# A change to a kernel

A Trainium2 kernel in raw Bass. Each change is traced through the code before it is run; then its result is given, and at the end why.

## The inputs

From the reference program:

~~~python
kernel_name = 'mk_adaln_ffn_d1_seqx_r2_1dd338'
~~~

The reference program's inputs, by name, type and shape:

~~~text
x: float32 [4, 1024, 512]
cond_512: float32 [4, 256]
L0_cond_W: float32 [1536, 512]
L0_cond_b: float32 [512]
L0_ffn_w1: float32 [2048, 512]
L0_ffn_b1: float32 [2048]
L0_ffn_w2: float32 [512, 2048]
L0_ffn_b2: float32 [512]
~~~

## The kernel

This version passes the check below. Parts that the changes do not touch are left out, as marked.

~~~python
from contextlib import ExitStack
import concourse.bass as bass
from concourse import mybir
ALU = mybir.AluOpType
ACT = mybir.ActivationFunctionType
AX = mybir.AxisListType
F32 = mybir.dt.float32
F32R = mybir.dt.float32r
F16 = mybir.dt.float16
I32 = mybir.dt.int32
I16 = mybir.dt.int16
I8 = mybir.dt.int8
U8 = mybir.dt.uint8
P = 128
TB = 512
# ... lines 16 to 21 stand in the diff
    B, S, D = x.shape
    C = cond.shape[1]
    F = w1.shape[0]
    T = B * S
    NB = T // TB
    KD = D // P
    FT = F // P
    TJ = TB // P
    KC = 2 * KD
    CK = C // P
    Q = P // 4
    SLOTS = NB // 2
    FQ = FT // 4
    WC = 4 * D
    HALF = TB // 2
    HB = FT * TB
# ... lines 38 to 42 left out
    x_blocks = x.rearrange("b s d -> (b s) d").rearrange("(n j p) d -> n p j d", p=P, j=TJ)
    x_squares = x.rearrange("b s d -> (b s) d").rearrange("(n q i) (c e) -> n c i q e", q=TQ, i=R, c=CG)
    out_blocks = out.rearrange("b s d -> (b s) d").rearrange("(n j p) d -> n p j d", p=P, j=TJ)
    cw_turned = cond_w.rearrange("(g p k) o -> g p k o", p=P, k=KD)
# ... lines 47 to 53 stand in the diff
            return stack.enter_context(nc.sbuf_tensor(name, shape, dt))
        def sem(name):
            return ctx.enter_context(nc.semaphore(name))
# ... lines 57 to 64 left out
        bias1 = sb("bias1", [P, KD, B])
        bias1_inv = sb("bias1_inv", [P, KD, B])
# ... lines 67 to 69 left out
        s_in_inv = sb("s_in_inv", [P, 1])
# ... lines 71 to 78 stand in the diff
        qb1 = sb("qb1", [P, FT])
# ... lines 80 to 84 left out
        s_h_inv = sb("s_h_inv", [P, 1])
# ... lines 86 to 92 stand in the diff
        pool_q = sb("pool_q", [P, 2 * WC])
        with ExitStack() as first:
            x_in = sb("x_in", [P, 2, TJ * D], F32, first)
            x_hi = sb("x_hi", [P, 2, KD, TB], F32R, first)
# ... lines 97 to 99 left out
        hidden = sb("hidden", [P, SLOTS * HB])
        raw = hidden[:, 2 * HB:4 * HB]
# ... lines 102 to 104 left out
        w_steps = pool_r[:, 3 * KD * D:3 * KD * D + WC // 4].bitcast(I8)
        w_h = [pool_r[:, 3 * KD * D + WC // 4:3 * KD * D + WC // 4 + WC // 2].bitcast(F16),
                pool_r[:, WC // 2:WC].bitcast(F16)]
        rows = pool_r[:, 15 * WC // 4:4 * WC]
        cond_rows = rows[0:B, 0:C].rearrange("b (k p) -> b k p", k=CK)
        condb_rows = rows[0:KD, C:C + P]
# ... lines 111 to 117 stand in the diff
        WS = [quarters[:, i] for i in range(4)]
        def x_quarters(m):
# ... lines 120 to 126 stand in the diff
        PAIRS = [(2, 2, 3), (4, 0, 1), (6, 2, 3)]
        last_tiles_at = [(n, ft) for f in (2, 1) for ft in (FG - f, FT - f) for n in (NB - 2, NB - 1)]
# ... lines 129 to 140 stand in the diff
        R1, R2, R5 = (bank[0], bank[3], bank[6]), (bank[1], bank[4]), (bank[2], bank[5], bank[7])
        x0_landed = [sem(f"x0_landed{j}") for j in range(TJ)]
# ... lines 143 to 151 left out
        dve_step = sem("dve_step")
# ... lines 153 to 163 left out
        w_h_ready = sem("w_h_ready")
        w_turned = [sem("w_turned0"), sem("w_turned1")]
# ... lines 166 to 168 left out
        bias_done = sem("bias_done")
# ... lines 170 to 172 left out
        last_peaked = sem("last_peaked")
# ... lines 174 to 188 stand in the diff
        p_done = {i: sem(f"p{i}_done") for i in (1, 2, 3, 4, 5, 6, 7)}
# ... lines 190 to 196 left out
        h_done = sem("h_done")
        h_taken = sem("h_taken")
        spilled = [sem("spilled0"), sem("spilled1")]
# ... lines 200 to 212 stand in the diff
                      R2[g % 2]]
# ... lines 214 to 219 stand in the diff
            def load_x(n, par):
# ... lines 221 to 223 left out
            def load_chunk(c):
                landed = w_landed[c % 2] if c < NB - 1 else last_w_landed
                if c < KD:
                    sp.dma_start(w_rows[c].rearrange("p (j d) -> p j d", j=4), w1_chunks[c]).then_inc(landed, 16)
                else:
                    sp.dma_start(w_rows[c], w2_chunks[c - KD]).then_inc(landed, 16)
            for j in range(TJ):
                sp.dma_start(x_in[:, 0, j * D:(j + 1) * D], x_blocks[0, :, j, :]).then_inc(x0_landed[j], 16)
            for k in range(1, KD):
                sp.dma_start(cw_in[:, k, :], cw_turned[0, :, k, :]).then_inc(cw_landed[k], 16)
# ... lines 234 to 240 stand in the diff
                    dst = w1_t[:, 4 * c:4 * c + 4, :, :].rearrange("p f k q -> p (f k) q")
                else:
                    dst = w2_t[:, :, (c - KD) * P:(c - KD + 1) * P]
                sp.dma_start_transpose(dst, w_hs[c]).then_inc(w_turned[c % 2], 16)
# ... lines 245 to 248 left out
            for n in range(1, NB - 1):
# ... lines 250 to 260 left out
                if n < NB - 2:
                    sp.wait_ge(w_steps_ready, 4 * n)
# ... lines 263 to 275 stand in the diff
            for n in range(2):
# ... lines 277 to 282 stand in the diff
                sp.wait_ge(c11_taken, 4 * (half + 1))
# ... lines 284 to 290 left out
            def load_xres(i):
                sp.dma_start(x_res[:, i * WC:(i + 1) * WC].rearrange("p (j d) -> p j d", d=D), x_blocks[i + SLOTS]
                             ).then_inc(xres_landed[i % 2], 16)
            sp.wait_ge(p_done[4], 2 * FG)
            load_xres(0)
            sp.wait_ge(xres_landed[0], 16)
            load_xres(2)
            sp.wait_ge(h_done, 2 * FT + 8)
            load_xres(1)
            sp.wait_ge(xres_landed[1], 16)
# ... lines 301 to 337 stand in the diff
        @block.gpsimd
        def _(pool):
            pool.memset(ident[:, :], 0.0).then_inc(zeroed, 1)
            pool.memset(ident_h[:, :], 0.0).then_inc(zeroed, 1)
            pool.wait_ge(zeroed, 2)
# ... lines 343 to 353 stand in the diff
                ins.then_inc(pool_step, 1)
                pool.wait_ge(pool_step, done[0])
            def sum_w(f):
                at = slice(2 * f, 2 * f + 2)
                step(pool.tensor_tensor(WS[0][:, at], W21[:, at], W22[:, at], ALU.add))
                step(pool.tensor_tensor(WS[1][:, at], WS[0][:, at], W11[:, at], ALU.subtract))
                pool.tensor_tensor(WS[2][:, at], W11[:, at], W21[:, at], ALU.subtract).then_inc(ws_ready, 1)
                pool.tensor_tensor(WS[3][:, at], W12[:, at], WS[1][:, at], ALU.subtract).then_inc(ws_ready, 1)
# ... lines 362 to 368 left out
            for par in range(2):
                pool.wait_ge(w_turned[par], 16 * KD // 2)
            pool.wait_ge(w_steps_ready, 4 * (NB - 1))
            pool.wait_ge(act_q_ready, 1)
            sum_w(0)
            sum_w(1)
            pool.wait_ge(act_q_ready, 3)
            pool.wait_ge(first_act_ready, KD + 1)
# ... lines 377 to 392 stand in the diff
            def keep_warm(products, moving, free_bank):
# ... lines 394 to 403 left out
            def relation(n, ot):
                pe.wait_ge(rel_taken, KD * (n - 1) + ot + 1)
                for k in range(KD):
                    if ot == 0:
                        pe.wait_ge(lo_ready, KD * n + k + 1)
                    for w, v in ((cw_hi, x_hi), (cw_hi, x_lo), (cw_lo, x_hi)):
                        mm = product(n, k, ot, w, v)
                mm.then_inc(rel_done, 1)
            keep_warm(26, ident_h[:, :], REL[0])
            for j in range(TJ):
                pe.wait_ge(x0_landed[j], 16)
                for k in range(KD):
                    mm = turned_by_pe(j, k)
# ... lines 417 to 495 left out
            for k in range(1, KD):
                pe.wait_ge(first_act_ready, k + 2)
                for ft in range(BANKS):
                    mm = pe.matmul(bank[ft][:, :], w1_t[:, ft, k, :], act_q[:, k * TB:(k + 1) * TB],
# ... lines 500 to 504 left out
            pe.wait_ge(act_q_ready, 1)
            for ft in range(FT):
                product1(1, ft)
            def part(i, G, w, v, to, start=False):
                for k in range(HK):
                    mm = pe.matmul(to[:, :], w[:, G % FG, k, :], v[:, k * TB:(k + 1) * TB],
                                   start=(start and k == 0), stop=(k == HK - 1),
                                   skip_group_check=not start)
                mm.then_inc(p_done[i], 1)
            def old_tile(b):
                return BANKS + FT + BANKS + b + 1
# ... lines 516 to 528 stand in the diff
                    pe.wait_ge(c21_taken, G - 2)
                part(1, G, W11, x11, R1[G % 3], start=True)
            def part2(G):
                _, _, x21, _ = x_quarters(PAIRS[G // FG][0])
# ... lines 533 to 537 left out
            def part5(G):
                pe.wait_ge(xs_ready, G // FG + 1)
# ... lines 540 to 569 left out
            def plain_tile(n, ft, to):
                for k in range(KD):
                    mm = pe.matmul(to[:, :], w1_t[:, ft, k, :], act_q[:, (n * KD + k) * TB:(n * KD + k + 1) * TB],
# ... lines 573 to 595 left out
            pe.wait_ge(c12_taken, GROUPS)
            for par in range(2):
                pe.wait_ge(w_turned[par], 16 * NB // 2)
            keep_warm(6, w2_t[:, 0, :], R5[0])
# ... lines 600 to 638 stand in the diff
            def take_hi(n, k):
                act.wait_ge(x_turned, KD * n + k + 1)
                act.activation(x_hi[:, n % 2, k, :], XT[k][:, :] if n == 0 else x_t[:, k, :],
                               ACT.Copy, accum_out=xsum[:, n * KD + k:n * KD + k + 1]).then_inc(hi_ready, 1)
            def round_w(c):
                act.wait_ge(winv_ready, c + 1)
                act.wait_ge(w_h_ready, c)
                for j in range(4):
                    t = 0 if c >= KD else j
                    act.activation(w_steps[:, j * D:(j + 1) * D], w_rows[c][:, j * D:(j + 1) * D], ACT.Copy,
                                   scale=winv[:, c % 2 + c // (NB - 1), t:t + 1]).then_inc(w_steps_ready, 1)
            def cast_w(c):
                act.wait_ge(w_steps_ready, 4 * (c + 1))
                if c == NB - 1:
# ... lines 653 to 659 stand in the diff
            act.dma_start(b1_rows, b1.rearrange("(k p) -> k p", p=P)).then_inc(rows_landed, 16)
            for k in range(KD):
                act.wait_ge(cw_landed[k], 16)
                act.activation(cw_hi[:, k, :], cw_in[:, k, :], ACT.Copy).then_inc(cw_hi_ready, 1)
# ... lines 664 to 674 left out
            act.activation(raw[:, (NB * KD - 1) * TB:NB * KD * TB], REL[KD - 1][:, :], ACT.Copy).then_inc(last_taken, 1)
# ... lines 676 to 696 stand in the diff
                act.wait_ge(p_done[1], G + 1)
                act.activation(hidden_tile(PAIRS[G // FG][1], G % FG), R1[G % 3][:, :], ACT.Identity,
                               bias=qb1[:, G % FG:G % FG + 1]).then_inc(p1_kept, 1)
            def keep_x(G):
                act.wait_ge(p_done[6], G + 1)
                act.activation(hidden_tile(PAIRS[G // FG][2], G % FG), R1[G % 3][:, :], ACT.Identity,
                               bias=qb1[:, G % FG:G % FG + 1]).then_inc(x_kept, 1)
            def keep5(G):
# ... lines 705 to 711 stand in the diff
                    for par in range(2):
                        act.wait_ge(spilled[par], 16 + 16 * FQ * (G // FG))
                if G >= 1:
                    keep_x(G - 1)
# ... lines 716 to 751 stand in the diff
            def step(ins):
                done[0] += 1
                ins.then_inc(dve_step, 1)
                dve.wait_ge(dve_step, done[0])
            def mark(ins):
                done[0] += 1
                ins.then_inc(dve_step, 1)
                return done[0]
# ... lines 760 to 778 left out
            def scale_w(n):
                w2_rows = n >= KD
                cols = 1 if w2_rows else 4
# ... lines 782 to 788 left out
                step(dve.tensor_scalar(wmax[:, par, 0:cols], wmax[:, par, 0:cols], EPS, 1.0 / 127.0,
                                       ALU.max, ALU.mult))
# ... lines 791 to 798 stand in the diff
                dve.wait_ge(cols_turned, 1)
# ... lines 800 to 838 left out
            dve.wait_ge(bias_done, 1)
            dve.tensor_copy(bias_parts, XT[0][:, :]).then_inc(parts_ready, 1)
            take_relation(n, 0)
            scale_w(NB - 1)
            take_relation(n, 1)
# ... lines 844 to 850 stand in the diff
                                        condb_col[:, k:k + 1], None, ALU.add)
            step(ins)
# ... lines 853 to 858 left out
            def scale_of(count, scale, inverse, ready):
                dve.wait_ge(top_spread, count)
                all_tops = XT[0][:, 0:P]
                step(dve.tensor_scalar(all_tops, all_tops, 1.0 / 255.0, EPS / 255.0, ALU.mult, ALU.max,
# ... lines 863 to 868 stand in the diff
            scale_of(1, s_in, s_in_inv, s_in_known)
# ... lines 870 to 879 stand in the diff
                if i == 1:
                    dve.tensor_scalar(bias1_inv[:, :, :], bias1[:, :, :], s_in_inv[:, 0:1], None, ALU.mult
                                      ).then_inc(s_in_ready, 1)
            def rounded(value, as_int, kept):
                step(dve.tensor_copy(as_int, value))
                step(dve.tensor_scalar(kept, value, -INT_EDGE, INT_EDGE, ALU.max, ALU.min))
                step(dve.tensor_tensor(value, value, kept, ALU.subtract))
                step(dve.tensor_tensor(value, value, as_int, ALU.add))
            step(dve.tensor_scalar(s1[:, :], sw1[:, :], s_in[:, 0:1], None, ALU.mult))
# ... lines 889 to 914 stand in the diff
                                         accum_out=hmax[:, ft:ft + 1]).then_inc(taken, 1)
            def take11(G):
                dve.wait_ge(p_done[2], G + 1)
                dve.wait_ge(p1_kept, G + 1)
                add_tile(PAIRS[G // FG][1], G % FG, R2[G % 2], c11_taken)
            def take12(G):
                dve.wait_ge(p_done[3], G + 1)
                dve.wait_ge(x_kept, G + 1)
                add_tile(PAIRS[G // FG][2], G % FG, R5[G % 3], c12_taken)
            def take22(G):
                dve.wait_ge(p_done[7], G + 1)
                dve.wait_ge(p5_kept, G + 1)
                add_tile(PAIRS[G // FG][2], FG + G % FG, R1[G % 3], c22_taken)
            def take21(G):
# ... lines 929 to 935 stand in the diff
                        dve.wait_ge(spilled[par], 16 + 16 * FQ * (G // FG))
# ... lines 937 to 941 left out
                if G >= FG:
                    dve.wait_ge(c12_taken, G - FG + 1)
                take11(G)
                if G >= 1:
                    if G > FG:
                        dve.wait_ge(c21_taken, G - FG)
# ... lines 948 to 951 left out
            for i, (n, ft, y_bank) in enumerate(last_tiles):
# ... lines 953 to 962 left out
                if i == 7:
                    dve.wait_ge(h_taken, BANKS + 2 * FT + 7)
                    dve.wait_ge(c12_taken, GROUPS)
                    dve.wait_ge(c21_taken, GROUPS)
                    step(dve.tensor_tensor(htop[:, :], hmax[:, :], s1[:, :], ALU.mult))
                    step(dve.tensor_reduce(col[:, :], htop[:, :], AX.X, ALU.max))
                dve.wait_ge(h_done, 2 * FT + i + 1)
                if i % 2 == 1:
                    dve.wait_ge(h_taken, BANKS + 2 * FT + i)
                take_tile((n - SLOTS) * HB + ft * TB, y_bank, ft, h_taken)
            dve.wait_ge(h_taken, BANKS + 2 * FT + 8)
            dve.tensor_scalar(col[:, :], hmax[:, FT - 1:FT], s1[:, FT - 1:FT], col[:, 0:1], ALU.mult, ALU.max
# ... lines 975 to 1053 stand in the diff
    import numpy as _np
    import concourse.bacc as _bacc
# ... lines 1056 to 1068 left out
~~~

## The check

Each version is built for the chip and then run in the instruction-level simulator with its race detector on. The run must end, and the outputs must be finite and agree with the reference within bounds. A version can fail by a data race, a semaphore race, a deadlock, NaN or inf, wrong values, a read of memory that it has not written, or a refusal by the build. The simulator fills memory that was never written with NaN and refuses most reads of bytes that still belong to an earlier tile. The race detector takes semaphore waits and drains, with what follows from them, as order. Queue order serves between TensorE's matmuls and transposes, except in the row-tile case below; on another engine it does not order a compute instruction's write after an earlier compute instruction's read, whatever the distance. It also counts as data races, when nothing orders them, two engines on one PSUM bank and 32-partition quadrant, reads included; two matmuls from different row tiles of one tiling mode into one bank and quadrant; and two Pool instructions in which different Q7 cores both read or both write the same 16 partitions, the cores being counted from each operand's start partition. A wait on an engine's compute instruction covers its earlier compute instructions. Most reads of SBUF or PSUM bytes last written under another tensor's name are refused, padding included.

## Change 1, to the kernel above

~~~diff
--- before.py
+++ after.py
@@ -16,6 +16,8 @@
 EPS = 1e-8
 LOWEST = -3.0e38
 INT_EDGE = 2.0 ** 31
+OFFSET = 1024.0
+OFFSET_PAIR = 2.0 ** 73 * (1.0 + 25600.0 / 2 ** 23)
 BANKS = 8
 CONDB_AT, B1_AT = 64, 128
 def adaln_quantized_ffn(nc, x, cond, cond_w, cond_b, w1, b1, w2, b2, out):
@@ -47,7 +49,7 @@
     cw_rows = cond_w.rearrange("(k p) o -> p k o", p=P)
     w1_chunks = w1.rearrange("(c j p) d -> c p j d", p=P, j=4)
     w2_chunks = w2.rearrange("(c p) f -> c p f", p=P)
-    end_rows = nc.dram_tensor("end_rows", [2 * D], F32, kind="Internal").ap()
+    end_rows = nc.dram_tensor("end_rows", [3 * D], F32, kind="Internal").ap()
     spill = nc.dram_tensor("hidden_spill", [SLOTS, P, HB], F32, kind="Internal").ap()
     with ExitStack() as ctx:
         def sb(name, shape, dt=F32, stack=ctx):
@@ -71,8 +73,10 @@
         wmax = sb("wmax", [P, 2, 4])
         winv = sb("winv", [P, 3, 4])
         sw1 = sb("sw1", [P, FT])
-        ends = sb("ends", [P, 2, KD])
-        sw2, b2_units = ends[:, 0, :], ends[:, 1, :]
+        ends = sb("ends", [P, 3, KD])
+        sw2, b2_units, off2 = ends[:, 0, :], ends[:, 1, :], ends[:, 2, :]
+        w1_sum = sb("w1_sum", [P, FT])
+        w2_sum = sb("w2_sum", [P, KD])
         sw2_inv = sb("sw2_inv", [P, KD])
         s1 = sb("s1", [P, FT])
         s1_inv = sb("s1_inv", [P, FT])
@@ -86,7 +90,7 @@
         s_quant = sb("s_quant", [P, FT])
         ends_b = sb("ends_b", [P, 2 * D])
         s2_b, b2_b = ends_b[:, 0:D], ends_b[:, D:2 * D]
-        steps = sb("steps", [P, 2, 4, TB], I16)
+        steps = sb("steps", [P, 2, 4, TB], F16)
         w1_t = sb("w1_t", [P, FT, KD, P], F16)
         w2_t = sb("w2_t", [P, FT, D], F16)
         pool_r = sb("pool_r", [P, NB * 1024])
@@ -111,7 +115,7 @@
         b1_rows = rows[0:FT, C + P:C + 2 * P]
         bias_in = rows[:, 0:(KD + CK) * Q].rearrange("p (k q) -> p k q", q=Q)
         act_q = pool_r[:, :].bitcast(F16)
-        act_i = pool_r[:, :].bitcast(I16)
+        act_low = pool_r[:, :].bitcast(U8).rearrange("p (e two) -> p e two", two=2)[:, :, 0]
         FG, HK = FT // 2, KD // 2
         quarters = pool_q[:, :].bitcast(F16).rearrange("p (s f k q) -> p s f k q", s=4, f=FG, k=HK)
         W11, W12, W21, W22 = (w1_t[:, f * FG:(f + 1) * FG, k * HK:(k + 1) * HK, :] for f in range(2) for k in range(2))
@@ -120,7 +124,7 @@
             halves = act_q[:, m * KD * TB:(m + 2) * KD * TB].rearrange("p (n h c) -> p n h c", n=2, h=2)
             return halves[:, 0, 0], halves[:, 1, 0], halves[:, 0, 1], halves[:, 1, 1]
         QT = HK * TB
-        steps_h = steps[:, :, :, :].bitcast(F16).rearrange("p a b t -> p (a b t)")
+        steps_h = steps[:, :, :, :].rearrange("p a b t -> p (a b t)")
         XS = [[act_q[:, 3 * KD * TB:3 * KD * TB + QT]] + [steps_h[:, i * QT:(i + 1) * QT] for i in range(1, 4)],
               [act_q[:, i * QT:(i + 1) * QT] for i in range(4)],
               [act_q[:, (4 + i) * QT:(5 + i) * QT] for i in range(4)]]
@@ -129,12 +133,15 @@
         GROUPS = FG * len(PAIRS) - 2
         x_res = pool_r
         w_in = pool_q[:, :].rearrange("p (b c) -> p b c", b=2)
-        hid_q = [w1_t[:, :, :, :].rearrange("p f k q -> p f (k q)"),
-                 pool_q[:, :].bitcast(F16).rearrange("p (f t) -> p f t", t=TB)]
+        hid_q = [pool_q[:, :].bitcast(F16).rearrange("p (f t) -> p f t", t=TB),
+                 w1_t[:, :, :, :].rearrange("p f k q -> p f (k q)")]
+        hid_words = [pool_q[:, :], w1_t[:, :, :, :].rearrange("p f k q -> p (f k q)").bitcast(F32)]
+        hid_low = [words.bitcast(U8).rearrange("p (f t two) -> p f t two", t=TB, two=2)[:, :, :, 0]
+                   for words in hid_words]
         bias_parts = steps[:, 0, 0:2, :].bitcast(F32).rearrange("p a b -> p (a b)")
+        off2_b = bias_parts
         w_rows = [w_in[:, c % 2, :] for c in range(NB - 1)] + [x_in[:, 0, :]]
         w_hs = [w_h[c % 2] for c in range(NB - 1)] + [x_in[:, 1, WC // 2:WC].bitcast(F16)]
-        steps_u8 = steps[:, :, :, :].bitcast(U8).rearrange("p a b t -> p (a b t)")
         bank = [ctx.enter_context(nc.psum_tensor(f"bank{i}", [P, 512], F32)) for i in range(BANKS)]
         XT = bank[0:4]
         REL = bank[4:8]
@@ -174,15 +181,16 @@
         last_taken = sem("last_taken")
         s_in_known = sem("s_in_known")
         s_in_ready = sem("s_in_ready")
-        act_steps_ready = sem("act_steps_ready")
         qb_ready = sem("qb_ready")
         first_act_ready = sem("first_act_ready")
         s_h_ready = sem("s_h_ready")
+        act_filled = sem("act_filled")
+        hid_filled = sem("hid_filled")
+        consts_ready = sem("consts_ready")
         act_q_ready = sem("act_q_ready")
         ends_ready = sem("ends_ready")
         ends_out = sem("ends_out")
         ends_landed = sem("ends_landed")
-        act_q_late = sem("act_q_late")
         ws_ready = sem("ws_ready")
         xs_ready = sem("xs_ready")
         pool_step = sem("pool_step")
@@ -200,13 +208,10 @@
         reloaded = [sem("reloaded0"), sem("reloaded1")]
         xres_landed = [sem("xres_landed0"), sem("xres_landed1")]
         s_quant_ready = sem("s_quant_ready")
-        steps_ready = sem("steps_ready")
-        first_steps_ready = sem("first_steps_ready")
         first_hid_ready = sem("first_hid_ready")
         hid_ready = sem("hid_ready")
         y_done = sem("y_done")
         y_taken = sem("y_taken")
-        sums_ready = sem("sums_ready")
         stored = [sem("stored0"), sem("stored1")]
         g = GROUPS
         last_banks = [R1[g % 3], R2[g % 2], R5[g % 3], R2[(g - 1) % 2], R1[(g - 2) % 3], R5[(g - 2) % 3], R1[g % 3],
@@ -214,6 +219,8 @@
         last_tiles = [(n, ft, to) for (n, ft), to in zip(last_tiles_at, last_banks)]
         last_pieces = [(j, bank[TJ + j], slice(0, D)) for j in range(TJ - 1)]
         last_pieces += [(TJ - 1, bank[BANKS - 1], slice(0, D // 2)), (TJ - 1, bank[0], slice(D // 2, D))]
+        def tiles_to(n):
+            return n * FT - 1 if n else -1
         block = ctx.enter_context(nc.Block())
         @block.sync
         def _(sp):
@@ -234,7 +241,6 @@
             load_x(1, 1)
             for par in range(2):
                 sp.sem_inc(spilled[par], 16)
-                sp.sem_inc(reloaded[par], 16)
             def turn_w(c):
                 sp.wait_ge(w_h_ready, c + 1)
                 if c < KD:
@@ -263,13 +269,8 @@
                     load_chunk(n + 1)
                 turn_w(n - 1)
             turn_w(NB - 2)
-            sp.wait_ge(ends_ready, 1)
-            sp.dma_start(end_rows.rearrange("(h c p) -> p h c", p=P, h=2), ends[:, :, :],
-                         allow_slow_non_contiguous=True).then_inc(ends_out, 16)
             sp.wait_ge(w_turned[1], 16 * (NB // 2 - 1))
             turn_w(NB - 1)
-            sp.wait_ge(ends_out, 16)
-            sp.dma_start(ends_b[:, :], end_rows.partition_broadcast(P)).then_inc(ends_landed, 16)
             def spill_quarter(n, q):
                 sp.dma_start(spill[n, :, q * 4 * TB:(q + 1) * 4 * TB],
                              hidden[:, n * HB + q * 4 * TB:n * HB + (q + 1) * 4 * TB]).then_inc(spilled[n % 2], 16)
@@ -277,6 +278,14 @@
                 for q in range(FQ):
                     sp.wait_ge(h_taken, BANKS + FT * n + 4 * (q + 1))
                     spill_quarter(n, q)
+                    if n == 0 and q == 1:
+                        sp.wait_ge(ends_ready, 1)
+                        sp.dma_start(end_rows.rearrange("(h c p) -> p h c", p=P, h=3), ends[:, :, :],
+                                     allow_slow_non_contiguous=True).then_inc(ends_out, 16)
+                    if n == 1 and q == 0:
+                        sp.wait_ge(ends_out, 16)
+                        sp.dma_start(ends_b[:, :], end_rows[0:2 * D].partition_broadcast(P)).then_inc(ends_landed, 16)
+                        sp.dma_start(off2_b, end_rows[2 * D:3 * D].partition_broadcast(P)).then_inc(ends_landed, 16)
             for par in range(2):
                 sp.wait_ge(spilled[par], 16 + 16 * FQ)
             for half in range(2):
@@ -301,37 +310,33 @@
             load_xres(3)
             for par in range(2):
                 sp.wait_ge(spilled[par], 16 + 16 * FQ * SLOTS // 2)
-            def reload(n, it, par):
-                sp.wait_ge(reloaded[par], 16 + 16 * FQ * it)
+            def reload(n):
                 for q in range(FQ):
-                    sp.wait_ge(hid_ready, 2 + FQ * n + q + 1)
-                    sp.dma_start(
-                        hidden[:, bass.ds(n * HB + q * 4 * TB, 4 * TB)],
-                        spill[bass.ds(n, 1), :, q * 4 * TB:(q + 1) * 4 * TB].rearrange("a p c -> (a p) c")
-                    ).then_inc(reloaded[par], 16)
-            def store(n, slot, blk, par):
-                sp.wait_ge(y_taken, 2 + n + 1)
-                sp.dma_start(out_blocks[bass.ds(blk, 1), :, :, :].rearrange("a p j d -> (a p) j d"),
-                             x_res[:, bass.ds(slot * WC, WC)].rearrange("p (j d) -> p j d", d=D)
-                             ).then_inc(stored[par], 16)
-            with sp.Fori(0, SLOTS // 2) as it:
-                for par in range(2):
-                    reload(2 * it + par, it, par)
-                for par in range(2):
-                    n = 2 * it + par
-                    store(n, n, n + SLOTS, par)
-                    sp.wait_ge(stored[par], 16 * (it + 1))
-                    sp.wait_ge(xres_landed[par], 16 * (SLOTS // 2 + it))
-                    sp.dma_start(x_res[:, bass.ds(n * WC, WC)].rearrange("p (j d) -> p j d", d=D),
-                                 x_blocks[bass.ds(n, 1), :, :, :].rearrange("a p j d -> (a p) j d")
-                                 ).then_inc(xres_landed[par], 16)
-            for n in range(SLOTS - 1):
-                store(n + SLOTS, n, n, n % 2)
-            n = SLOTS - 1
+                    sp.wait_ge(hid_ready, tiles_to(n) + 4 * (q + 1))
+                    sp.dma_start(hidden[:, n * HB + q * 4 * TB:n * HB + (q + 1) * 4 * TB],
+                                 spill[n, :, q * 4 * TB:(q + 1) * 4 * TB]).then_inc(reloaded[n % 2], 16)
+            def store(n):
+                slot = n % SLOTS
+                sp.wait_ge(y_taken, TJ * (n + 1))
+                sp.dma_start(out_blocks[(n + SLOTS) % NB],
+                             x_res[:, slot * WC:(slot + 1) * WC].rearrange("p (j d) -> p j d", d=D)
+                             ).then_inc(stored[n % 2], 16)
+            sp.wait_ge(first_hid_ready, 2)
+            reload(0)
+            for n in range(SLOTS):
+                if n < SLOTS - 1:
+                    reload(n + 1)
+                store(n)
+                sp.wait_ge(stored[n % 2], 16 * (n // 2 + 1))
+                sp.wait_ge(xres_landed[n % 2], 16 * (SLOTS // 2 + n // 2))
+                sp.dma_start(x_res[:, n * WC:(n + 1) * WC].rearrange("p (j d) -> p j d", d=D), x_blocks[n]
+                             ).then_inc(xres_landed[n % 2], 16)
+            for n in range(SLOTS, NB - 1):
+                store(n)
             for i, (j, _, cols) in enumerate(last_pieces):
-                sp.wait_ge(y_taken, 2 + NB - 1 + i + 1)
-                sp.dma_start(out_blocks[n, :, j, cols],
-                             x_res[:, n * WC + j * D + cols.start:n * WC + j * D + cols.stop]
+                sp.wait_ge(y_taken, TJ * (NB - 1) + i + 1)
+                sp.dma_start(out_blocks[SLOTS - 1, :, j, cols],
+                             x_res[:, (SLOTS - 1) * WC + j * D + cols.start:(SLOTS - 1) * WC + j * D + cols.stop]
                              ).then_inc(stored[1], 16)
             sp.wait_ge(stored[0], 16 * SLOTS)
             sp.wait_ge(stored[1], 16 * (SLOTS - 1 + len(last_pieces)))
@@ -343,11 +348,24 @@
             for m in (ident, ident_h):
                 pool.affine_select(out=m[:, :], in_=m[:, :], compare_op=ALU.not_equal, fill=1.0, base=0,
                                    pattern=[[-1, P]], channel_multiplier=1).then_inc(ident_ready, 1)
+            def fill(words, i, filled):
+                pool.memset(words[:, i * 1024:(i + 1) * 1024], OFFSET_PAIR).then_inc(filled, 1)
             for n in range(1, NB):
                 for k in range(KD):
                     pool.wait_ge(hi_ready, KD * n + k + 1)
                     pool.tensor_tensor(x_lo[:, n % 2, k, :], x_t[:, k, :], x_hi[:, n % 2, k, :].bitcast(F32),
                                        ALU.subtract).then_inc(lo_ready, 1)
+                if n == 1:
+                    fill(pool_r, 0, act_filled)
+            pool.wait_ge(w_turned[1], 16 * (NB // 2 - 1))
+            fill(pool_r, 1, act_filled)
+            pool.wait_ge(bias_done, 1)
+            for i in range(2, 6):
+                fill(pool_r, i, act_filled)
+            pool.wait_ge(w_turned[0], 16 * NB // 2)
+            pool.wait_ge(w_h_ready, NB)
+            for i in range(6, 8):
+                fill(pool_r, i, act_filled)
             done = [0]
             def step(ins):
                 done[0] += 1
@@ -377,16 +395,20 @@
             sum_x(0)
             sum_w(2)
             sum_w(3)
-            pool.wait_ge(act_steps_ready, 4 * KD)
-            at = slice(4 * KD * TB, 5 * KD * TB)
-            pool.tensor_scalar(act_q[:, at], act_i[:, at], 0.0, 255.0, ALU.max, ALU.min).then_inc(act_q_ready, 1)
-            pool.wait_ge(act_q_ready, 4)
-            pool.wait_ge(act_q_late, 2)
+            pool.wait_ge(act_q_ready, 5)
             pool.wait_ge(h_done, 2 * FT)
             sum_x(1)
-            pool.wait_ge(act_q_late, 3)
+            pool.wait_ge(act_q_ready, NB - 1)
             pool.wait_ge(p_done[4], FG)
             sum_x(2)
+            for i in (3, 5, 6, 7):
+                pool.wait_ge(p_done[i], GROUPS)
+            for i in range(4):
+                fill(hid_words[0], i, hid_filled)
+            pool.wait_ge(p_done[4], GROUPS)
+            pool.wait_ge(h_done, 2 * FT + 8)
+            for i in range(4):
+                fill(hid_words[1], i, hid_filled)
         @block.tensor
         def _(pe):
             pe.wait_ge(ident_ready, 2)
@@ -516,13 +538,7 @@
             def part1(G):
                 x11, _, x21, _ = x_quarters(PAIRS[G // FG][0])
                 if G % FG == 0:
-                    if G // FG == 0:
-                        pe.wait_ge(act_q_ready, 3)
-                    elif G // FG == 1:
-                        pe.wait_ge(act_q_ready, 4)
-                        pe.wait_ge(act_q_late, 2)
-                    else:
-                        pe.wait_ge(act_q_late, 3)
+                    pe.wait_ge(act_q_ready, 2 * (G // FG) + 3)
                 if G < 3:
                     pe.wait_ge(h_taken, old_tile(3 * G))
                 else:
@@ -600,39 +616,35 @@
             pe.wait_ge(top_ready, 1)
             spread_top()
             keep_warm(5, w2_t[:, 0, :], R5[0])
-            pe.sem_inc(y_done, 1)
-            def product2(n, par, tiles, first=False):
+            def product2(n, j, ft, y_bank, cols):
+                return pe.matmul(y_bank[:, cols], hid_q[n % 2][:, ft, j * P:(j + 1) * P], w2_t[:, ft, cols],
+                                 start=(ft == 0), stop=(ft == FT - 1))
+            for n in range(2):
+                if n == 1:
+                    pe.wait_ge(consts_ready, 1)
                 for ft in range(FT):
-                    if first and ft in (1, 2, 4):
-                        pe.wait_ge(first_hid_ready, (3, 4, None, 5)[ft - 1])
-                    elif first and ft in (3, 6):
-                        pe.wait_ge(hid_ready, 2 + ft // 3)
-                    elif not (first and ft == 0) and ft % 4 == 0:
-                        pe.wait_ge(hid_ready, 2 + FQ * n + ft // 4 + 1)
-                    for j in tiles:
-                        if first and ft == 0 and j % 2 == 0:
+                    if n > 0 or ft > 0:
+                        pe.wait_ge(hid_ready, tiles_to(n) + ft + 1)
+                    for j in range(TJ):
+                        if n == 0 and ft == 0 and j % 2 == 0:
                             pe.wait_ge(first_hid_ready, j // 2 + 1)
-                        mm = pe.matmul(bank[TJ * par + j][:, :], hid_q[par][:, ft, j * P:(j + 1) * P],
-                                       w2_t[:, ft, :], start=(ft == 0), stop=(ft == FT - 1))
-                mm.then_inc(y_done, 1)
-            for n in range(2):
-                pe.wait_ge(y_taken, n + 1)
-                product2(n, n, range(TJ), first=(n == 0))
-            with pe.Fori(1, NB // 2 - 1) as it:
-                for par in range(2):
-                    pe.wait_ge(y_taken, 2 * it + par + 1)
-                    product2(2 * it + par, par, range(TJ))
-            pe.wait_ge(y_taken, NB - 2 + 1)
-            product2(NB - 2, 0, range(TJ))
-            pe.wait_ge(y_taken, NB - 1 + 1)
+                        mm = product2(n, j, ft, bank[TJ * n + j], slice(0, D))
+                        if ft == FT - 1:
+                            mm.then_inc(y_done, 1)
+            for n in range(2, NB - 1):
+                for j in range(TJ):
+                    pe.wait_ge(y_taken, TJ * (n - 2) + j + 1)
+                    for ft in range(FT):
+                        if j == 0:
+                            pe.wait_ge(hid_ready, tiles_to(n) + ft + 1)
+                        mm = product2(n, j, ft, bank[TJ * (n % 2) + j], slice(0, D))
+                    mm.then_inc(y_done, 1)
+            n = NB - 1
+            pe.wait_ge(hid_ready, tiles_to(NB))
             for i, (j, y_bank, cols) in enumerate(last_pieces):
-                if i == TJ:
-                    pe.wait_ge(y_taken, NB + 1)
+                pe.wait_ge(y_taken, TJ * (n - 2) + j + 1 if i < TJ else TJ * (n - 1) + 1)
                 for ft in range(FT):
-                    if i == 0 and ft % 4 == 0:
-                        pe.wait_ge(hid_ready, 2 + FQ * (NB - 1) + ft // 4 + 1)
-                    mm = pe.matmul(y_bank[:, cols], hid_q[1][:, ft, j * P:(j + 1) * P], w2_t[:, ft, cols],
-                                   start=(ft == 0), stop=(ft == FT - 1))
+                    mm = product2(n, j, ft, y_bank, cols)
                 mm.then_inc(y_done, 1)
         @block.scalar
         def _(act):
@@ -653,7 +665,14 @@
                     act.wait_ge(x_turned, KD * NB)
                 elif c >= 2:
                     act.wait_ge(w_turned[c % 2], 16 * (c // 2))
-                act.activation(w_hs[c], w_steps, ACT.Copy).then_inc(w_h_ready, 1)
+                if c >= KD:
+                    act.activation(w_hs[c], w_steps, ACT.Copy, accum_out=w2_sum[:, c - KD:c - KD + 1]
+                                   ).then_inc(w_h_ready, 1)
+                    return
+                for j in range(4):
+                    ins = act.activation(w_hs[c][:, j * D:(j + 1) * D], w_steps[:, j * D:(j + 1) * D], ACT.Copy,
+                                         accum_out=w1_sum[:, 4 * c + j:4 * c + j + 1])
+                ins.then_inc(w_h_ready, 1)
             act.dma_start(cw_in[:, 0, :], cw_turned[0, :, 0, :]).then_inc(cw_landed[0], 16)
             act.dma_start(cond_rows, cond.rearrange("b (k p) -> b k p", p=P)).then_inc(rows_landed, 16)
             act.dma_start(condb_rows, cond_b.rearrange("(k p) -> k p", p=P)).then_inc(rows_landed, 16)
@@ -676,21 +695,15 @@
             act.wait_ge(last_taken, 1)
             cast_w(NB - 1)
             act.wait_ge(s_in_ready, 1)
-            act.wait_ge(w_turned[1], 16 * (NB // 2 - 1))
-            act_steps = steps_u8[:, 0:KD * TB]
-            def round_act(n, to):
+            def round_act(n):
+                act.wait_ge(act_filled, n + 1)
                 for k in range(KD):
-                    act.activation(to[:, k * TB:(k + 1) * TB], raw[:, (n * KD + k) * TB:(n * KD + k + 1) * TB],
-                                   ACT.Identity, scale=s_in_inv[:, 0:1], bias=bias1_inv[:, k, n // 2:n // 2 + 1]
-                                   ).then_inc(act_steps_ready, 1)
-            for n in range(1, 5):
-                round_act(n, act_i[:, n * KD * TB:(n + 1) * KD * TB])
-            act.wait_ge(w_turned[0], 16 * NB // 2)
-            for i, n in enumerate((6, 5, 7)):
-                act.wait_ge(act_q_late, i)
-                round_act(n, act_steps)
-                act.wait_ge(act_steps_ready, KD * (5 + i))
-                act.activation(act_q[:, n * KD * TB:(n + 1) * KD * TB], act_steps, ACT.Copy).then_inc(act_q_late, 1)
+                    at = slice((n * KD + k) * TB, (n * KD + k + 1) * TB)
+                    ins = act.activation(act_low[:, at], raw[:, at], ACT.Identity, scale=s_in_inv[:, 0:1],
+                                         bias=bias1_inv[:, k, n // 2:n // 2 + 1])
+                ins.then_inc(act_q_ready, 1)
+            for n in range(1, NB):
+                round_act(n)
             def hidden_tile(slot, ft):
                 return hidden[:, slot * HB + ft * TB:slot * HB + (ft + 1) * TB]
             def keep1(G):
@@ -705,7 +718,7 @@
                 act.wait_ge(p_done[5], G + 1)
                 act.activation(hidden_tile(PAIRS[G // FG][2], FG + G % FG), R5[G % 3][:, :], ACT.Identity,
                                bias=qb1[:, FG + G % FG:FG + G % FG + 1]).then_inc(p5_kept, 1)
-            act.wait_ge(act_steps_ready, KD * (NB - 1))
+            act.wait_ge(act_q_ready, NB - 1)
             act.wait_ge(qb_ready, 1)
             for G in range(GROUPS + 1):
                 if G % FG == 0 and G > 0:
@@ -716,36 +729,20 @@
                 if G < GROUPS:
                     keep1(G)
                     keep5(G)
-            def quantize_hidden(n, slot, q):
-                act.wait_ge(hid_ready, FQ * n + q + 1)
-                for f in range(4):
-                    ft = 4 * q + f
-                    ins = act.activation(steps[:, q % 2, f, :], hidden[:, bass.ds(slot * HB + ft * TB, TB)],
-                                         ACT.Copy, scale=s_quant[:, ft:ft + 1])
-                ins.then_inc(steps_ready, 1)
             act.wait_ge(s_h_ready, 1)
             act.activation(s_quant[:, :], s1[:, :], ACT.Copy, scale=s_h_inv[:, 0:1]).then_inc(s_quant_ready, 1)
             act.wait_ge(s_quant_ready, 1)
-            act.sem_inc(steps_ready, 1)
-            for ft in range(1, 8):
-                ins = act.activation(steps[:, ft // 4, ft % 4, :], hidden[:, ft * TB:(ft + 1) * TB], ACT.Copy,
-                                     scale=s_quant[:, ft:ft + 1])
-                if ft < 4 or ft == 5:
-                    ins.then_inc(first_steps_ready, 1)
-            ins.then_inc(steps_ready, 1)
-            for q in range(2, FQ):
-                quantize_hidden(0, 0, q)
-            for q in range(FQ):
-                quantize_hidden(1, 1, q)
-            with act.Fori(2, SLOTS) as slot:
-                for q in range(FQ):
-                    quantize_hidden(slot, slot, q)
-            with act.Fori(0, SLOTS // 2) as it:
-                for par in range(2):
-                    slot = 2 * it + par
-                    act.wait_ge(reloaded[par], 16 + 16 * FQ * (it + 1))
-                    for q in range(FQ):
-                        quantize_hidden(SLOTS + slot, slot, q)
+            for n in range(NB):
+                if n < 2:
+                    act.wait_ge(hid_filled, 4 * (n + 1))
+                else:
+                    act.wait_ge(y_done, TJ * (n - 1))
+                if n >= SLOTS:
+                    act.wait_ge(reloaded[n % 2], 16 * FQ * ((n - SLOTS) // 2 + 1))
+                for ft in range(1 if n == 0 else 0, FT):
+                    act.activation(hid_low[n % 2][:, ft, :],
+                                   hidden[:, n % SLOTS * HB + ft * TB:n % SLOTS * HB + (ft + 1) * TB],
+                                   ACT.Copy, scale=s_quant[:, ft:ft + 1]).then_inc(hid_ready, 1)
         @block.vector
         def _(dve):
             done = [0]
@@ -791,8 +788,6 @@
                 dve.tensor_copy(sw2[:, n - KD:n - KD + 1] if w2_rows else sw1[:, 4 * n:4 * n + 4],
                                 wmax[:, par, 0:cols]).then_inc(sw_ready, 1)
                 dve.reciprocal(winv[:, par + n // (NB - 1), 0:cols], wmax[:, par, 0:cols]).then_inc(winv_ready, 1)
-            dve.sem_inc(hid_ready, 2)
-            dve.sem_inc(y_taken, 1)
             step(dve.memset(hmax[:, :], LOWEST))
             step(dve.memset(raw_max[:, :], LOWEST))
             def take_columns():
@@ -844,7 +839,9 @@
             dve.wait_ge(sw_ready, NB)
             dve.wait_ge(b2_landed, 16)
             step(dve.reciprocal(sw2_inv[:, :], sw2))
-            dve.tensor_tensor(b2_units, b2_units, sw2_inv[:, :], ALU.mult).then_inc(ends_ready, 1)
+            step(dve.tensor_tensor(b2_units, b2_units, sw2_inv[:, :], ALU.mult))
+            dve.wait_ge(w_h_ready, KD)
+            step(dve.tensor_scalar(w1_sum[:, :], w1_sum[:, :], -OFFSET, None, ALU.mult))
             dve.wait_ge(bias_done, 2)
             for k in range(KD):
                 ins = dve.tensor_scalar(bias1[:, k, :], XT[3][:, k * B:(k + 1) * B],
@@ -863,6 +860,7 @@
                                        accum_out=scale[:, :]))
                 dve.reciprocal(inverse[:, :], scale[:, :]).then_inc(ready, 1)
                 dve.wait_ge(ready, 1)
+            dve.wait_ge(act_filled, 1)
             dve.wait_ge(rel_done, NB * KD)
             dve.tensor_scalar(bias_parts, REL[KD - 1][:, :], bias1[:, KD - 1, B - 1:B], col[:, 0:1],
                               ALU.add, ALU.max, accum_out=col[:, :]).then_inc(last_peaked, 1)
@@ -870,10 +868,8 @@
             for i, (k, cols) in enumerate([(0, slice(0, HALF)), (0, slice(HALF, TB))]
                                           + [(k, slice(0, TB)) for k in range(1, KD)]):
                 at = slice(k * TB + cols.start, k * TB + cols.stop)
-                step(dve.tensor_scalar(steps[:, 1, k, cols], raw[:, at], bias1[:, k, 0:1],
-                                       s_in_inv[:, 0:1], ALU.add, ALU.mult))
-                dve.tensor_scalar(act_q[:, at], steps[:, 1, k, cols], 0.0, 255.0,
-                                  ALU.max, ALU.min).then_inc(first_act_ready, 1)
+                dve.tensor_scalar(act_low[:, at], raw[:, at], bias1[:, k, 0:1], s_in_inv[:, 0:1],
+                                  ALU.add, ALU.mult).then_inc(first_act_ready, 1)
                 if i == 0:
                     dve.wait_ge(last_taken, 1)
                     dve.sem_inc(h_taken, BANKS)
@@ -889,26 +885,23 @@
             step(dve.reciprocal(s1_inv[:, :], s1[:, :]))
             step(dve.tensor_tensor(qb1[:, :], b1_col[:, :], s1_inv[:, :], ALU.mult))
             rounded(qb1[:, :], qb1_i[:, :], qb1_t[:, :])
+            step(dve.tensor_tensor(qb1[:, :], qb1[:, :], w1_sum[:, :], ALU.add))
             dve.sem_inc(qb_ready, 1)
-            def clip_act(n):
-                dve.wait_ge(act_steps_ready, KD * n)
-                at = slice(n * KD * TB, (n + 1) * KD * TB)
-                dve.tensor_scalar(act_q[:, at], act_i[:, at], 0.0, 255.0, ALU.max, ALU.min).then_inc(act_q_ready, 1)
-            clip_act(1)
             def take_tile(at, y_bank, ft, taken):
                 dve.tensor_scalar(hidden[:, at:at + TB], y_bank[:, :], qb1[:, ft:ft + 1], hmax[:, ft:ft + 1],
                                   ALU.add, ALU.max, accum_out=hmax[:, ft:ft + 1]).then_inc(taken, 1)
-            def take_h(n, clips):
+            def take_h(n):
                 dve.wait_ge(h_taken, BANKS + FT * n)
                 for ft in range(FT):
                     if n == 0 and ft == FT // 4:
                         dve.wait_ge(w_turned[1], 16 * NB // 2)
+                    if n == 0 and ft == FT // 2:
+                        dve.wait_ge(w_h_ready, NB)
+                        dve.tensor_scalar(off2, w2_sum[:, :], -OFFSET, None, ALU.mult).then_inc(ends_ready, 1)
                     dve.wait_ge(h_done, FT * n + ft + 1)
                     take_tile(n * HB + ft * TB, bank[ft % BANKS], ft, h_taken)
-                    if ft in clips:
-                        clip_act(clips[ft])
-            take_h(0, {5: 2, 13: 3})
-            take_h(1, {})
+            take_h(0)
+            take_h(1)
             def add_tile(slot, ft, y_bank, taken):
                 tile = hidden[:, slot * HB + ft * TB:slot * HB + (ft + 1) * TB]
                 dve.tensor_tensor_reduce(tile, tile, y_bank[:, :], 1.0, hmax[:, ft:ft + 1], ALU.add, ALU.max,
@@ -929,7 +922,7 @@
                 dve.wait_ge(p_done[4], G + 1)
                 take_tile(PAIRS[G // FG][1] * HB + (FG + G % FG) * TB, R1[G % 3], FG + G % FG, c21_taken)
             dve.wait_ge(h_taken, BANKS + 2 * FT)
-            dve.wait_ge(act_steps_ready, KD * (NB - 1))
+            dve.wait_ge(act_q_ready, NB - 1)
             for G in range(GROUPS):
                 if G % FG == 2 and G > FG:
                     for par in range(2):
@@ -975,79 +968,32 @@
                               ).then_inc(top_ready, 1)
             dve.wait_ge(xs_ready, len(PAIRS))
             scale_of(2, s_h, s_h_inv, s_h_ready)
-            def cast_hidden(n, q, par):
-                dve.wait_ge(steps_ready, FQ * n + q + 1)
-                if q == 0:
-                    dve.wait_ge(y_done, n)
-                dve.tensor_scalar(hid_q[par][:, 4 * q:4 * q + 4, :], steps[:, q % 2, :, :], 0.0, 255.0,
-                                  ALU.max, ALU.min).then_inc(hid_ready, 1)
-            last_x = (SLOTS - 1) * WC
-            def finish_last():
-                for i, (j, y_bank, cols) in enumerate(last_pieces):
-                    y, xs = y_bank[:, cols], x_res[:, last_x + j * D + cols.start:last_x + j * D + cols.stop]
-                    dve.wait_ge(y_done, NB - 1 + 2 + i)
-                    step(dve.tensor_tensor(y, y, s2_b[:, cols], ALU.mult))
-                    dve.tensor_tensor(xs, xs, y, ALU.add).then_inc(y_taken, 1)
-            def finish(n, par, slot, landed, casts=()):
-                xs = [x_res[:, bass.ds(slot * WC + j * D, D)] for j in range(TJ)]
-                ys = [bank[TJ * par + j][:, :] for j in range(TJ)]
-                dve.wait_ge(xres_landed[par], landed)
-                for j in range(TJ):
-                    dve.tensor_tensor(xs[j], xs[j], b2_b, ALU.add).then_inc(sums_ready, 1)
-                dve.wait_ge(y_done, n + 2)
-                for j in range(TJ):
-                    dve.tensor_tensor(ys[j], ys[j], s2_b, ALU.mult).then_inc(sums_ready, 1)
-                for q in casts:
-                    cast_hidden(n + 2, q, par)
-                for j in range(TJ):
-                    dve.wait_ge(sums_ready, 2 * TJ * n + TJ + j + 1)
-                    ins = dve.tensor_tensor(xs[j], xs[j], ys[j], ALU.add)
-                ins.then_inc(y_taken, 1)
+            dve.wait_ge(hid_filled, 4)
             for cols in (slice(0, HALF), slice(HALF, TB)):
-                step(dve.tensor_scalar(steps[:, 0, 0, cols], hidden[:, cols], s1[:, 0:1], s_h_inv[:, 0:1],
-                                       ALU.mult, ALU.mult))
-                dve.tensor_scalar(hid_q[0][:, 0, cols], steps[:, 0, 0, cols], 0.0, 255.0, ALU.max, ALU.min
-                                  ).then_inc(first_hid_ready, 1)
-            for par in range(2):
-                dve.wait_ge(w_turned[par], 16 * NB // 2)
-            for f in range(1, 4):
-                dve.wait_ge(first_steps_ready, f)
-                dve.tensor_scalar(hid_q[0][:, f, :], steps[:, 0, f, :], 0.0, 255.0, ALU.max, ALU.min
-                                  ).then_inc(first_hid_ready if f < 3 else hid_ready, 1)
-            dve.wait_ge(first_steps_ready, 4)
-            dve.tensor_scalar(hid_q[0][:, 4:6, :], steps[:, 1, 0:2, :], 0.0, 255.0, ALU.max, ALU.min
-                              ).then_inc(first_hid_ready, 1)
-            dve.wait_ge(steps_ready, 2)
-            dve.tensor_scalar(hid_q[0][:, 6:8, :], steps[:, 1, 2:4, :], 0.0, 255.0, ALU.max, ALU.min
-                              ).then_inc(hid_ready, 1)
-            dve.wait_ge(ends_landed, 16)
+                dve.tensor_scalar(hid_low[0][:, 0, cols], hidden[:, cols], s1[:, 0:1], s_h_inv[:, 0:1],
+                                  ALU.mult, ALU.mult).then_inc(first_hid_ready, 1)
+            dve.wait_ge(ends_landed, 32)
             step(dve.tensor_scalar(s2_b, s2_b, s_h[:, 0:1], None, ALU.mult))
             step(dve.tensor_scalar(b2_b, b2_b, s_h_inv[:, 0:1], None, ALU.mult))
-            cast_hidden(0, 2, 0)
             rounded(b2_b, bank[4][:, :].bitcast(I32), bank[5][:, :])
-            dve.sem_inc(y_taken, 1)
-            cast_hidden(0, 3, 0)
-            step(dve.tensor_tensor(b2_b, b2_b, s2_b, ALU.mult))
-            with dve.Fori(0, SLOTS // 2) as it:
-                for par in range(2):
-                    n = 2 * it + par
-                    for q in range(FQ):
-                        cast_hidden(n + 1, q, 1 - par)
-                    finish(n, par, n, 16 * (it + 1))
-            for slot in range(SLOTS - 2):
-                n = SLOTS + slot
-                for q in range(FQ):
-                    cast_hidden(n + 1, q, (n + 1) % 2)
-                finish(n, n % 2, slot, 16 * (SLOTS // 2 + slot // 2 + 1), casts=(0, 1) if n == NB - 3 else ())
-            dve.wait_ge(xres_landed[1], 16 * SLOTS)
-            for j in range(TJ):
-                xs = x_res[:, last_x + j * D:last_x + (j + 1) * D]
-                x_summed = mark(dve.tensor_tensor(xs, xs, b2_b, ALU.add))
-            dve.wait_ge(dve_step, x_summed)
-            for q in range(2, FQ):
-                cast_hidden(NB - 1, q, 1)
-            finish(NB - 2, 0, SLOTS - 2, 16 * SLOTS)
-            finish_last()
+            step(dve.tensor_tensor(b2_b, b2_b, off2_b, ALU.add))
+            dve.sem_inc(consts_ready, 1)
+            def finish(n, i, j, y_bank, cols):
+                y = y_bank[:, cols]
+                at = n % SLOTS * WC + j * D
+                xs = x_res[:, at + cols.start:at + cols.stop]
+                dve.wait_ge(y_done, TJ * n + i + 1)
+                step(dve.tensor_tensor(y, y, b2_b[:, cols], ALU.add))
+                step(dve.tensor_tensor(y, y, s2_b[:, cols], ALU.mult))
+                dve.tensor_tensor(xs, xs, y, ALU.add).then_inc(y_taken, 1)
+            for n in range(NB):
+                dve.wait_ge(xres_landed[n % 2], 16 * (n // 2 + 1))
+                if n < NB - 1:
+                    for j in range(TJ):
+                        finish(n, j, j, bank[TJ * (n % 2) + j], slice(0, D))
+                else:
+                    for i, (j, y_bank, cols) in enumerate(last_pieces):
+                        finish(n, i, j, y_bank, cols)
     return nc
 _INS = ['x', 'cond_512', 'L0_cond_W', 'L0_cond_b', 'L0_ffn_w1', 'L0_ffn_b1', 'L0_ffn_w2', 'L0_ffn_b2']
 def kernel(**inputs):
~~~

### Trace

1. Hunks in order.
   - Constants OFFSET and OFFSET_PAIR. `end_rows` and `ends` grow to three parts (off2). `w1_sum` and `w2_sum` are new. `steps` becomes F16.
   - `act_low` and `hid_low` are views of the even bytes. `hid_q[0]` and `hid_q[1]` swap buffers. `off2_b` aliases `bias_parts`.
   - New semaphores act_filled, hid_filled and consts_ready. The late, steps and sums semaphores go.
   - SP: the initial `sem_inc(reloaded)` goes, the ends DMAs move into the spill loop, and reload and store are unrolled.
   - Pool: fills of pool_r, pool_q and w1_t, and changed waits.
   - PE: part1 waits and unrolled `product2`.
   - ACT: accumulator outputs in `cast_w`, direct `round_act`, direct hidden quantising.
   - DVE: corrections by -OFFSET times the sums, act block 0 written directly, new `finish`.

2. Encoding. 0x64006400 as fp32 has exponent field 200 and mantissa 0x6400 = 25600, so it is 2^73·(1+25600/2^23), the constant given. As fp16, 0x6400 is 1024 with step 1, so low byte u gives 1024+u. `act_low` takes byte 0 of each pair, the low byte. Closed.

3. Do fast-product sums stay exact in fp16? `sum_w` builds W21+W22, minus W11, and so on, without touching the offset. `sum_x` is left out. The matching form uses x12-x11, x22-(x12-x11), x22-x12 and one more difference. Those carry 0 or 1024 of offset, at most 1534, which is exact. Nothing printed contradicts that form.

4. Corrections. Layer 1 gains 1024·sum(w1 row). `w1_sum[:, 4c+j]` has the layout of `sw1[:, 4n:4n+4]`, and -1024 times it goes into qb1, which is added once per tile. Layer 2: off2 is added to b2_b after rounding and before s2_b scales y. The values are integers; for ordinary weights the sums are a few million, below 2^24. Closed.

5. Sizes, taking D=512, NB=8, KD=4, FT=16, SLOTS=4, FQ=4 and TJ=4. `fill` covers 1024 words, which is KD·TB fp16. Eight cover pool_r. Four cover pool_q (4096 words) and four cover w1_t (8192 fp16). SBUF growth is tens of words.

6. Fills of pool_r. w_h[1] is words 1024:2048, last read by turn_w(5), and `wait_ge(w_turned[1], 48)` covers c=1,3,5. w_steps and w_h[0] lie in fills 6 and 7; w_turned[0] at 64 and w_h_ready at 8 cover them. Fills 2 to 5 cover words 2048:6144 after `bias_done` 1. What lives there and where PE raises bias_done are in omitted lines. If the cw parts are there and a relation of block 7 follows the bias product, that would be a data race. It cannot be settled here.

7. act_q_ready now counts blocks 1 to 7. part1 waits 3, 5 and 7 for pairs (2,3), (4,5) and (6,7), which is right. round_act(7) waits act_filled 8, and the fills wait for earlier turns and casts and for `bias_done` 1. No cycle.

8. Ends. off2 is issued by DVE before take ft=8. SP waits ends_ready after h_taken 16, which ft=7 gives. No cycle. The two broadcast DMAs share ends_landed and the only wait is for the total, 32. off2_b occupies steps fp16 0:1024 while the XS[0] parts begin at 1024. Closed.

9. Hidden fills. pool_q waits for p_done 3, 5, 6 and 7 at GROUPS. w1_t waits p_done[4] at GROUPS and h_done 40, the last plain tile. Both follow the PE readers. ACT waits hid_filled 4 and then 8; DVE waits 4 before its two half tiles. Closed.

10. hid_ready. ACT gives 15 for block 0, then 16 each. PE wants ft for n=0, 16n+ft for later blocks, and 127 for all. ACT reuses a buffer for n≥2 after y_done 4(n-1), the end of product n-2. Right.

11. Output banks. n=2..6 wait y_taken 4(n-2)+j+1. The last pieces wait 21 to 24, and 25 for bank[0]. `rounded` uses bank[4] and bank[5], and PE block 1 waits consts_ready. Closed.

12. reloaded. ACT waits `16 * FQ * ((n - SLOTS) // 2 + 1)`: n=4 wants reloaded[0] at 64, n=5 wants reloaded[1] at 64, n=6 and 7 want 128. SP runs reload(0); at n=0 reload(1) and store(0); at n=1 reload(2), which again increments reloaded[0]. Does anything make SP wait for reload(0) to finish first? The old `sp.wait_ge(reloaded[par], 16 + 16 * FQ * it)` did, and it is removed. The new waits are hid_ready 35 (ACT has quantised slot 2's first tiles, with no reload needed), y_taken 4, stored[0] and xres_landed[0]. None depends on reload(0).

13. Could queue order serve instead? The Trainium skill's DMA page says completion is not FIFO per issuing engine, and that two DMAs in flight on one semaphore let a wait pass before the earlier one has landed. So the 64 ACT awaits before block 4 can be made of three quarters of reload(0) and one of reload(2). ACT reaches that wait only after block 3, when reload(2) may already be issued. reload(3) against reload(1) is the same. The neighbouring code guards such pairs: `load_xres(0)`, then `wait_ge(xres_landed[0], 16)`, then `load_xres(2)`.

14. Stores. stored[0] is waited one by one up to n=3; later stores are awaited only in total. xres_landed is waited at 16·(2+n//2) before each new load. Both are fine, so reloaded is the lone case.

15. Weighing. The shared reloaded semaphore is a fault on the printed lines whatever the timing: different increments can meet ACT's wait for 64. The fill after bias_done is only a possibility behind omitted lines, though it would come earlier. Arithmetic, counts and banks otherwise close. The forecast is a semaphore race on reloaded[0], with reloaded[1] behind it.

Verdict before the run: it fails with a semaphore race (chance of passing: 13 in 100).

### Result

The version passed the check. It also gave the right result on a Trainium2 chip.

## Why change 1 passed

A near version failed with a data race:

~~~text
RaceCondition: Single-core race (core 0)
WRITE(hidden) without proper synchronization with prior op READ(hidden) which is DVE instruction #338, but this WRITE is only synchronized with DVE instructions through #337. The current op is SDMA packets on HWDGE queue of SP (qSPDynamicHW) engines 0,1,2,3,4,5,6,7,8,9,10,11,12,13,14,15 (#77 on engine 0).
[cut]
~~~

From that version to this one:

~~~diff
--- before.py
+++ after.py
@@ -322,4 +322,5 @@
                              x_res[:, slot * WC:(slot + 1) * WC].rearrange("p (j d) -> p j d", d=D)
                              ).then_inc(stored[n % 2], 16)
+            sp.wait_ge(first_hid_ready, 2)
             reload(0)
             for n in range(SLOTS):
~~~

The tightest new access is `reload(0)`, which rewrites slot 0 of `hidden` while block 0 is being quantised. Its first quarter waits `hid_ready` for `tiles_to(0) + 4` = 3. ACT supplies those counts from tiles 1, 2 and 3, because its block 0 loop starts at ft = 1. DVE reads tile 0 instead, in two halves that count on `first_hid_ready`. So `sp.wait_ge(first_hid_ready, 2)` is the only wait shown that orders the DMA behind both halves. Without it the message reports a DMA write of `hidden` against a DVE read, #338, with the wait chain reaching only #337. #338 is likely the first half tile. The count of 3 reaches DVE only through ACT's waits, the latest of them on `s_h_ready`, which DVE raises in `scale_of` before either half tile, so the chain covers neither half. The message does not print the instructions' code.

The shared `reloaded` semaphores also hold. SP issues `reload(2)` only after `stored[0]` reached 16. `store(0)` was issued after `reload(0)` and `reload(1)`, and its leading dimension is 128 partitions, as theirs is. The Trainium skill's DMA page gives k = 16 for that and says each engine's semaphore increment lands after every earlier write from that engine. All sixteen increments of `store(0)` therefore follow both reloads. `stored[1]` at 16 likewise precedes `reload(3)`. That the detector reasons in this way is likely, as its message names SDMA engines 0 to 15.

The trace in hindsight. Step 12 went wrong. It listed `stored[0]` among the waits and concluded "None depends on reload(0)", without putting that wait into SP's issue order: `reload(0)`, `reload(1)`, `store(0)`, then the wait for 16. Step 13 cited "not FIFO per issuing engine", but the DMA page's example is a later k = 1 DMA after a k = 16 one. Here both use 16 engines, and the same paragraph's strongly ordered increment closes the case. Step 14 called the `stored` waits fine and missed what they imply. Step 15 ranked the non-fault as certain on every schedule.

No step asked who reads tile 0 before `reload(0)`, although step 9 named the two half tiles and step 10 counted only 15 for block 0. Step 2 settled the encoding but not the removed clip: that the U8 write rounds and saturates to 0 to 255 was never raised. The passing result supports it.

To carry over. When DMAs share a semaphore, check whether a later DMA on as many engines, already waited for, carries the earlier ones' completion. When a DMA overwrites a buffer on one engine's count, check for a tile that another engine reads.
